# A change to a kernel

A Trainium2 kernel in raw Bass. Each change is traced through the code before it is run; then its result is given, and at the end why.

## The inputs

From the reference program:

~~~python
kernel_name = 'mk_gnn_ffn_d1_gnn_r16_ef57d3'
~~~

The reference program's inputs, by name, type and shape:

~~~text
x: float32 [3125, 256]
src: int32 [53125]
dst: int32 [53125]
edge_type_8: int32 [53125]
L0_gnn_weight: float32 [8, 256, 256]
L0_gnn_bias: float32 [256]
L0_ffn_gate_w: float32 [256, 16]
L0_ffn_gate_b: float32 [16]
L0_ffn_w1: float32 [16, 256, 512]
L0_ffn_w2: float32 [16, 256, 512]
L0_ffn_w3: float32 [16, 512, 256]
~~~

## The kernel

This version passes the check below. Parts that the changes do not touch are left out, as marked.

~~~python
from contextlib import ExitStack
import concourse.bass as bass
from concourse import mybir
F32 = mybir.dt.float32
F32R = mybir.dt.float32r
F16 = mybir.dt.float16
I32 = mybir.dt.int32
ALU = mybir.AluOpType
ACT = mybir.ActivationFunctionType
AX = mybir.AxisListType
P = 128
NODES, DIM, RELS = 3125, 256, 8
EDGES = 53125
EXPERTS, HIDDEN = 16, 512
EPS = 1e-5
KT = DIM // P
HT = HIDDEN // P
TP = 125
TILES = NODES // TP
XN = 6
OWN_ROWS = (11, 13, 16, 18, 20, 22, 24)
LOAD = 5
X_LOADS = TILES // LOAD
SPREAD = ((0, 112), (112, TP))
CE = 125
CHUNKS = EDGES // CE
TC = CHUNKS // TILES
GROUPS = ((0, 3), (3, 6), (6, 9), (9, 12), (12, 15), (15, 17))
NG = len(GROUPS)
HALF = NG // 2
GC = 3
EQ, EJ = 85, CHUNKS // 85
HELD = TC - 1
ODD = TILES // 2
EARLY = TILES + ODD
HOT = NG
HOT_AHEAD = 3
WIN = 32
KEYS = WIN * RELS
SPAN = 280
MAX_OFF = SPAN - WIN
TK = TP * RELS
BK = SPAN * RELS
GEN_W = 5
GEN_N = TP // GEN_W
SCALE = 2.0 ** 11
LOWEST = -3.0e38
NEVER = -30000.0
RO = RELS * DIM
QW = 512
PAIRS = 2 * NODES
SLOT_TILES = (PAIRS + EXPERTS * P) // P
SLOTS = SLOT_TILES * P
DIRECT = 4
OCT = 8
HALF_OCT = OCT // 2
AHEAD = 4
OCTS = -(-(SLOT_TILES + 2 - DIRECT) // OCT)
XS_TILES = OCTS * OCT
ZT = 7
W12 = 2 * KT * HIDDEN
W3 = HT * DIM
YR = 2 * (W12 + W3) // DIM
LAST_PAIRS = 2
FIRST_PART = 21
HOT_TILES = 18
MID_TOKEN = TILES // 2 * TP
E_STEP = 32
# ... lines 69 to 71 left out
def build(nc, x, src, dst, etype, w_rel, b_rel, gate_w, gate_b, w1, w2, w3, out):
    x_tab = nc.dram_tensor("x_tab", (NODES, 2 * DIM), F16, kind="Internal").ap()
    x2_tab = nc.dram_tensor("x2_tab", (NODES, DIM), F32, kind="Internal").ap()
    xs_tab = nc.dram_tensor("xs_tab", (XS_TILES * P, DIM), F32, kind="Internal").ap()
    y_tab = nc.dram_tensor("y_tab", (SLOTS, DIM), F32, kind="Internal").ap()
    with ExitStack() as ctx:
        def sb(name, shape, dt=F32):
            return ctx.enter_context(nc.sbuf_tensor(name, shape, dt))
        def sem(name):
            return ctx.enter_context(nc.semaphore(name))
        ident = sb("ident", [P, P])
        ones = sb("ones", [P, P])
        before = sb("before", [P, P], F16)
# ... lines 85 to 93 left out
        acc = sb("acc", [TP, TILES, DIM])
# ... lines 95 to 134 left out
        TG = [1, TILES, NG]
# ... lines 136 to 155 left out
        TE = [TP, TILES, EXPERTS]
        ET = [TP, EXPERTS, TILES]
# ... lines 158 to 171 left out
        EE = [TP, EXPERTS, EXPERTS]
# ... lines 173 to 223 left out
        wts2 = sb("wts2", [TP, 2, TILES])
# ... lines 225 to 227 left out
        pairs_i = sb("pairs_i", [1, 1], I32)
        early_i = sb("early_i", [1, 1], I32)
        final = sb("final", [1, 1], I32)
        end_i = sb("end_i", [1, 1], I32)
        y1 = x_sb
# ... lines 233 to 236 left out
        ps = ctx.enter_context(nc.psum_tensor("ps", [P, 8, QW], F32))
# ... lines 238 to 293 left out
        tiles_begun = sem("tiles_begun")
# ... lines 295 to 336 left out
        xsT_high = sem("xsT_high")
        xsT_ready = sem("xsT_ready")
        up1_done = sem("up1_done")
        up2_done = sem("up2_done")
        gate_ready = sem("gate_ready")
        hid_ready = sem("hid_ready")
        hid_turned = sem("hid_turned")
        hidT_high = sem("hidT_high")
        hidT_ready = sem("hidT_ready")
        y_done = sem("y_done")
        y_ready = sem("y_ready")
        y_stored = sem("y_stored")
        y_got = [sem(f"y_got{t}") for t in range(TILES)]
        part_done = sem("part_done")
        first_sum = sem("first_sum")
        out_ready = sem("out_ready")
        out_stored = sem("out_stored")
        block = ctx.enter_context(nc.Block())
        WIN_BANK, MSG_BANK, T_BANK, GATE_BANK = (0, 1, 2, 5, 6, 7), 3, 4, 4
        UP_BANK, XS_BANK, HID_BANK, Y_BANK = 0, 2, 3, 4
        SUM_BANK = (5, 6, 7, 0, 1, 2)
        CHOICE_STEPS = 6
        SWEEP_STEPS = 2 * CHOICE_STEPS + 7
        RANK_BANK, LATE_BANK, CODE_BANK, INV_BANK = 0, 2, 6, 5
        tab_stores = -(-SLOT_TILES // ZT)
        def bc(ap, shape, axis):
            return ap.unsqueeze(axis).to_broadcast(shape)
        def buffer(i, n0, n1):
            return sums[:, bass.ds(i % 2, 1), :, :, n0:n1].rearrange("p a k r n -> p (a k r) n")
        def low_hot(k, t):
            n = (t if t < HOT_TILES else t - HOT_TILES) * 2 + k
            return (hot_room if t < HOT_TILES else got_room)[:, n * P:(n + 1) * P]
        rank_at = ps[0:TP, RANK_BANK, 0:FIRST_PART * EXPERTS].rearrange("p (t e) -> p t e", e=EXPERTS)
        late_at = ps[0:TP, LATE_BANK, 0:(TILES + 1 - FIRST_PART) * EXPERTS].rearrange("p (t e) -> p t e", e=EXPERTS)
        def node_tile(i, b, single):
            return nc.s_assert_within(i * single + b, 0, TILES - 1,
                                      skip_runtime_bounds_check_because="single is zero in general sweeps, b in a single one")
        @block.sync
        def _(sp):
            early = src.rearrange("(t c e) -> t c e", c=TC, e=CE)
            sp.dma_start(early_src[0:TILES, :], early[:, HELD, :]).then_inc(early_in, 16)
            sp.dma_start(early_src[TILES:EARLY, :], early[0:2 * ODD, HELD - 1, :].rearrange("(t a) e -> t a e", a=2)[:, 1, :]).then_inc(early_in, 16)
            for n in range(X_LOADS):
                if n == 3:
                    for hbm, rows in ((dst, e_dst), (etype, e_typ), (src, e_src)):
                        sp.dma_start(rows, hbm.rearrange("(q e) -> q e", q=EQ)).then_inc(edges_in, 16)
                t0, t1 = n * LOAD, (n + 1) * LOAD
                rows = x[t0 * TP:t1 * TP, :].rearrange("(t p) d -> p t d", p=TP)
                for p0, p1 in SPREAD:
                    sp.dma_start(acc[p0:p1, t0:t1, :], rows[p0:p1, :, :]).then_inc(batch_moved[n], 16)
            sp.dma_start(bias[:, :], b_rel.rearrange("(a d) -> a d", a=1).to_broadcast([P, DIM])).then_inc(small_in, 16)
            sp.dma_start(gw_sb[:, :, :], gate_w.rearrange("(k p) e -> p k e", p=P)).then_inc(small_in, 16)
# ... lines 389 to 397 left out
            for n in range(tab_stores):
                t0, t1 = n * ZT, min((n + 1) * ZT, SLOT_TILES)
                sp.wait_ge(moved_on, n + 2)
                sp.dma_start(y_tab[t0 * P:t1 * P, :].rearrange("(t p) d -> p t d", p=P),
                             ffn[:, 0:(t1 - t0) * DIM].rearrange("p (t d) -> p t d", d=DIM)).then_inc(tabs_zeroed, 16)
            def load_expert(i, k, e):
                for hbm, at, n in ((w1, 0, KT), (w2, W12 // 2, KT), (w3, W12, HT)):
                    cols = W3 if hbm is w3 else W12 // 2
                    place = raw[:, k, at:at + cols].rearrange("p (k n) -> p k n", k=n)
                    sp.dma_start(place, hbm[bass.ds(e, 1), :, :].rearrange("a (k p) n -> p (a k) n", p=P)).then_inc(raw_in[k], 16)
            sp.wait_ge(counts_ready, 5)
            visits = sp.value_load(n_visits[0:1, 0:1], min_val=TILES, max_val=TILES * TILES * GEN_W)
            most = TILES * TILES * GEN_W
            before = sp.snap(visits // most * (most - TILES), min_val=0, max_val=most - TILES)
            def store_x2(n):
                t0, t1 = n * LOAD, (n + 1) * LOAD
                sp.wait_ge(x2_kept, before + (t1 + 1))
                sp.sem_inc(tiles_begun, 1)
                rows = x2_tab[t0 * TP:t1 * TP, :].rearrange("(t p) d -> p t d", p=TP)
                for p0, p1 in SPREAD:
                    sp.dma_start(rows[p0:p1, :, :], x_sb[p0:p1, t0:t1, :]).then_inc(x2_stored, 16)
# ... lines 419 to 429 left out
            def store_oct(q):
                for n in range(2):
                    sp.wait_ge(oct_got[n], (q + 1) * HALF_OCT * 16)
                    sp.sem_inc(tiles_begun, 1)
                    sp.dma_start(xs_tab[bass.ds((q * 2 + n) * HALF_OCT * P, HALF_OCT * P), :].rearrange("(t p) d -> p t d", p=P),
                                 xg[:, n * HALF_OCT:(n + 1) * HALF_OCT, :]).then_inc(xs_stored, 16)
                    sp.wait_ge(xs_stored, (q * 2 + n + 2) * 16)
                    sp.sem_inc(tiles_begun, 1)
            sp.sem_inc(xs_stored, 16)
            def load_next(e, k):
                sp.wait_ge(split12, e - 1)
                sp.wait_ge(split3, e - 1)
                sp.sem_inc(tiles_begun, 1)
                load_expert(e, k, sp.value_load(order[0:1, bass.ds(e, 1)], min_val=0, max_val=EXPERTS - 1))
            def store_octs(e):
                begin = sp.value_load(oct_end[0:1, bass.ds(e - 1, 1)], min_val=1, max_val=OCTS)
                end = sp.value_load(oct_end[0:1, bass.ds(e, 1)], min_val=1, max_val=OCTS)
                with sp.If(begin < end):
                    with sp.Fori(begin, end) as q:
                        store_oct(q)
# ... lines 450 to 461 left out
            for t in range(TILES):
                sp.wait_ge(out_ready, t + 1)
                sp.dma_start(out[t * TP + p0:t * TP + p1, :], acc[p0:p1, t, :]).then_inc(out_stored, 16)
            sp.wait_ge(out_stored, 2 * TILES * 16)
        @block.gpsimd
        def _(pool):
# ... lines 468 to 481 left out
            def gather_turn(n, turn):
                for g, (c0, c1) in enumerate(GROUPS):
                    pool.wait_ge(group_done, n * NG + g + 1)
                    pool.sem_inc(gathers_begun, 1)
                    for c in range(c0, min(c1, HELD - turn % 2)):
                        col = turn * TC + c
                        nc.gpsimd.indirect_dma_start(
                            got[:, c, :], None, x_tab,
                            bass.IndirectOffsetOnAxis(ap=gidx[:, col:col + 1], axis=0)).then_inc(gathered[g], 16)
# ... lines 491 to 520 left out
            def gather_oct(q):
                pool.wait_ge(xs_stored, (q * 2 + 1) * 16)
                pool.sem_inc(slot_free, 1)
                nc.gpsimd.tensor_copy(oct_idx[:, :], token[:, bass.ds(q * OCT + DIRECT, OCT)]).then_inc(oct_ready, 1)
                pool.wait_ge(oct_ready, q + 1)
                pool.sem_inc(slot_free, 1)
                for u in range(OCT):
                    nc.gpsimd.indirect_dma_start(
                        xg[:, u, :], None, x2_tab,
                        bass.IndirectOffsetOnAxis(ap=oct_idx[:, u:u + 1], axis=0)).then_inc(oct_got[u // HALF_OCT], 16)
# ... lines 531 to 552 left out
            def wait_stored(k, t):
                stored = pool.value_load(need[0:1, k, t:t + 1], min_val=16, max_val=(SLOT_TILES + 1) * 16)
                pool.wait_ge(y_stored, stored)
                pool.sem_inc(slot_free, 1)
# ... lines 557 to 564 left out
            for t in range(TILES):
# ... lines 566 to 570 left out
                if t >= YR:
                    pool.wait_ge(out_ready, t - YR + 1)
                nc.gpsimd.indirect_dma_start(
                    y2[:, t % YR, :], None, y_tab,
                    bass.IndirectOffsetOnAxis(ap=pos2[:, 1, t:t + 1], axis=0)).then_inc(y_got[t], 16)
        @block.scalar
        def _(act):
# ... lines 578 to 583 left out
            def spread_x(n):
                t0, t1 = n * LOAD, (n + 1) * LOAD
                act.wait_ge(stats_done, t1)
                nc.scalar.activation(dev[0:TP, t0:t1], mv[0:TP, t0:t1, 1], ACT.Sqrt, bias=eps[0:TP, 1:2], scale=SCALE ** -2).then_inc(dev_done, 1)
# ... lines 588 to 602 left out
            for n in range(8):
                k, rp = n // 4, n % 4
                act.wait_ge(w_turned, n + 1)
                nc.scalar.copy(wT[:, k, rp * QW:(rp + 1) * QW], ps[:, 5 + n % 3, :]).then_inc(wT_ready, 1)
            def held_rows(v, t, odd=None):
                act.wait_ge(group_done, v * NG + NG)
                act.sem_inc(tiles_begun, 1)
                if odd is not None:
                    col = bass.ds(odd, 1)
                    rows, bias_t, scale_t = odd_held[0:CE, col, :].rearrange("p a d -> p (a d)"), odd_shift[0:CE, col], odd_rstd[0:CE, col]
                    nc.scalar.activation(odd_xn[0:CE, :], rows, ACT.Identity, bias=bias_t, scale=scale_t).then_inc(odd_high, 1)
                    nc.scalar.activation(got[0:CE, HELD - 1, 0:DIM], rows, ACT.Identity, bias=bias_t, scale=scale_t).then_inc(odd_high, 1)
                col = bass.ds(t, 1)
                rows, bias_t, scale_t = held[0:CE, col, :].rearrange("p a d -> p (a d)"), shift_n[0:CE, col], rstd[0:CE, col]
                nc.scalar.activation(held_xn[0:CE, :], rows, ACT.Identity, bias=bias_t, scale=scale_t).then_inc(held_high, 1)
                nc.scalar.activation(got[0:CE, HELD, 0:DIM], rows, ACT.Identity, bias=bias_t, scale=scale_t).then_inc(held_high, 1)
            def clear_sums(v):
                act.wait_ge(tile_summed, v + 1)
                act.sem_inc(tiles_begun, 1)
                nc.scalar.copy(room[:, 0:KT * BK], zero[:, 0:1].to_broadcast([P, KT * BK])).then_inc(sums_clear, 1)
            def clear_tail(i):
                nc.scalar.copy(buffer(i, SPAN - TP, SPAN), zero[:, 0:1].unsqueeze(1).to_broadcast([P, KT * RELS, TP])).then_inc(tail_clear, 1)
            def spread(v):
                act.wait_ge(stats2_done, v + 1)
                nc.scalar.activation(dev2[0:TP, :], mv2[0:TP, 1:2], ACT.Sqrt, bias=eps[0:TP, 0:1]).then_inc(dev2_done, 1)
            def keep_x2(v, i, b):
                tile = node_tile(i, b, single)
                act.wait_ge(xn2_ready, v + 1)
                nc.scalar.copy(x_sb[0:TP, bass.ds(tile, 1), :].rearrange("p a d -> p (a d)"), xn2[0:TP, :]).then_inc(x2_kept, 1)
                act.wait_ge(x2_turned, v + 2)
                act.wait_ge(gate_done, v + 1)
                nc.scalar.copy(x2T[:, :, :], ps[:, T_BANK, 0:KT * TP].rearrange("p (k n) -> p k n", k=KT)).then_inc(x2T_ready, 1)
            def move_on(v, i, groups):
                act.wait_ge(win_added, groups + NG)
                act.sem_inc(tiles_begun, 1)
                act.wait_ge(tile_summed, v + 1)
                act.sem_inc(tiles_begun, 1)
                nc.scalar.copy(buffer(i + 1, 0, SPAN - TP), buffer(i, TP, SPAN)).then_inc(moved_on, 1)
            def clear_old(v, i):
                act.wait_ge(moved_on, v + 2)
                clear_tail(i)
# ... lines 644 to 648 left out
            with act.Fori(0, tiles_n) as b:
                with act.Fori(0, wins_n) as w:
# ... lines 651 to 665 left out
                    clear_old(v0 + 1, 1)
                    with act.Fori(1, ODD) as pair:
                        for at in range(2):
                            i = pair * 2 + at
# ... lines 670 to 680 left out
            def first_weights(k):
                act.wait_ge(raw_in[k], 48)
                nc.scalar.copy(part[:, 2 * k, :], raw[:, k, :]).then_inc(first_high, 1)
            first_weights(1)
            first_weights(0)
# ... lines 686 to 688 left out
            act.wait_ge(inv_hots, 1)
            nc.scalar.copy(upto_tile[:, 0:FIRST_PART - 1, :], rank_at[0:1, 1:, :]).then_inc(upto_kept, 1)
            nc.scalar.copy(upto_tile[:, FIRST_PART - 1:, :], late_at[0:1, :, :]).then_inc(upto_kept, 1)
            nc.scalar.activation(dev2[0:TP, :], mv2[0:TP, 1:2], ACT.Silu).then_inc(silu_loaded, 1)
            def load_xs(j, s):
                act.wait_ge(xs_stored, (j // HALF_OCT + 1) * 16)
                at = nc.s_assert_within(j - DIRECT, 0, XS_TILES - 1, skip_runtime_bounds_check_because="pairs are counted from 1")
                act.dma_start(xs[:, s, :], xs_tab[bass.ds(at * P, P), :]).then_inc(xs_in[s], 16)
            def high_xs(j, s, load=True):
                act.wait_ge(xs_turned, j + 1)
                nc.scalar.copy(xsT[:, 0, :, :], ps[:, XS_BANK, 0:DIM].rearrange("p (k n) -> p k n", k=KT)).then_inc(xsT_high, 1)
                if load:
                    load_xs(j + 2, s)
            def high_hid(j):
                act.wait_ge(hid_turned, j + 1)
                nc.scalar.copy(hidT[:, 0, :, :], ps[:, HID_BANK, :].rearrange("p (k n) -> p k n", k=HT)).then_inc(hidT_high, 1)
            def expert_tile(i, u, first=False, second=False, load=True):
                j = i * 2 + u
                if not first:
                    act.wait_ge(y_done, j)
                    high_hid(j - 1)
                if not first and not second:
                    store_y(j - 2)
                act.wait_ge(up1_done, j + 1)
                act.wait_ge(hid_ready, j)
                nc.scalar.activation(gate, ps[:, UP_BANK, :], ACT.Silu).then_inc(gate_ready, 1)
                act.wait_ge(up2_done, j + 1)
                high_xs(j + 1, 1 - u, load=load and not first)
            def store_y(j):
                act.wait_ge(y_ready, j + 2)
                act.dma_start(y_tab[bass.ds(j * P, P), :], y_sb).then_inc(y_stored, 16)
            act.wait_ge(owner_done, 3)
            act.sem_inc(tiles_begun, 1)
            final_j = act.value_load(final[0:1, 0:1], min_val=EXPERTS - 1, max_val=SLOT_TILES - 1)
            pairs = act.value_load(pairs_i[0:1, 0:1], min_val=EXPERTS // 2, max_val=SLOT_TILES // 2)
            early = act.value_load(early_i[0:1, 0:1], min_val=EXPERTS // 2 - LAST_PAIRS, max_val=SLOT_TILES // 2 - LAST_PAIRS)
            high_xs(0, 0, load=False)
            act.wait_ge(pos_done, 1)
            expert_tile(0, 0, first=True)
            expert_tile(0, 1, second=True)
            with act.Fori(1, early + (LAST_PAIRS - 1)) as i:
                for u in range(2):
                    expert_tile(i, u)
            for u in range(2):
                expert_tile(early + (LAST_PAIRS - 1), u, load=False)
            act.wait_ge(y_done, final_j + 1)
            high_hid(final_j)
            store_y(final_j - 1)
            store_y(final_j)
            act.wait_ge(xs_in[0], pairs * 16)
            act.wait_ge(xs_in[1], pairs * 16)
            act.sem_inc(tiles_begun, 1)
            banks = len(SUM_BANK)
            def keep_sum(t):
                if t >= banks:
                    act.wait_ge(out_ready, t - banks + 1)
                nc.scalar.copy(ps[0:TP, SUM_BANK[t % banks], 0:DIM], acc[:, t, :]).then_inc(first_sum, 1)
            p0, p1 = SPREAD[1]
            for t in range(banks):
                keep_sum(t)
            for t in range(TILES):
                act.wait_ge(out_ready, t + 1)
                if t + banks < TILES:
                    keep_sum(t + banks)
                act.dma_start(out[t * TP + p0:t * TP + p1, :], acc[p0:p1, t, :]).then_inc(out_stored, 16)
            act.wait_ge(y_stored, (pairs * 2 + 1) * 16)
            act.sem_inc(tiles_begun, 1)
        @block.vector
        def _(dve):
            steps = [0]
            def step(ins):
                steps[0] += 1
                ins.then_inc(vec_step, 1)
                dve.wait_ge(vec_step, steps[0])
            for free in (acc_added, logit_done, y_ready):
                dve.sem_inc(free, 1)
            dve.sem_inc(win_added, NG)
            v = nc.vector
            v.memset(eps[:, 0:1], EPS)
            v.memset(eps[:, 1:2], EPS / SCALE ** 2)
            v.memset(pass0[:, :], 0.0)
            v.memset(first_pass[:, :], 1.0)
# ... lines 771 to 777 left out
            v.tensor_copy(lane[:, :], token_i[0:TP, 2 * TILES:])
            v.memset(token[:, SLOT_TILES:], 0)
            v.memset(size_key[:, 0:2], 0.0)
            dve.wait_ge(early_turned, 1)
# ... lines 782 to 787 left out
            def statistics(n):
                t0, t1 = n * LOAD, (n + 1) * LOAD
                dve.wait_ge(batch_moved[n], 2 * 16)
                for t in range(t0, t1):
                    v.bn_stats(stat[0:TP, t, :], acc[:, t, :]).then_inc(stats_raw, 1)
                for t in range(t0, t1):
                    dve.wait_ge(stats_raw, t + 1)
                    v.bn_aggr(mv[0:TP, t, :], stat[0:TP, t, :]).then_inc(stats_done, 1)
            def scales(n):
                t0, t1 = n * LOAD, (n + 1) * LOAD
                dve.wait_ge(dev_done, n + 1)
                v.reciprocal(rstd[0:TP, t0:t1], dev[0:TP, t0:t1]).then_inc(rstd_raw, 1)
                dve.wait_ge(rstd_raw, n + 1)
                v.scalar_tensor_tensor(out=shift_n[0:TP, t0:t1], in0=mv[0:TP, t0:t1, 0], scalar=-1.0, in1=rstd[0:TP, t0:t1],
                                       op0=ALU.mult, op1=ALU.mult).then_inc(rstd_done, 1)
            def own_row(t):
                dve.wait_ge(rstd_done, t // LOAD + 1)
                dve.wait_ge(row_low, t - XN + 1)
                v.tensor_scalar(xn[0:TP, t % XN, :], acc[:, t, :], rstd[0:TP, t:t + 1], shift_n[0:TP, t:t + 1],
                                ALU.mult, ALU.add).then_inc(xn_own, 1)
            def low_row(t):
                if t + 1 in OWN_ROWS and (t + 1) % LOAD:
                    own_row(t + 1)
                if t in OWN_ROWS:
                    if t % LOAD == 0:
                        own_row(t)
                    dve.wait_ge(xn_own, OWN_ROWS.index(t) + 1)
                else:
                    dve.wait_ge(xn_ready, t + 1 - sum(n < t for n in OWN_ROWS))
                dve.wait_ge(row_high, t + 1)
                row = got[0:TP, t % (3 * LOAD), :]
                v.tensor_tensor(row[:, DIM:], xn[0:TP, t % XN, :], row[:, 0:DIM], ALU.subtract).then_inc(row_low, 1)
            def edge_keys():
                dve.wait_ge(edges_in, 3 * 16)
                step(v.tensor_copy(dst_f, e_dst))
                v.scalar_tensor_tensor(out=key_f, in0=dst_f, scalar=float(RELS), in1=e_typ, op0=ALU.mult, op1=ALU.add)
                v.tensor_copy(src_f, e_src)
                by_chunk = dst_f.rearrange("p (j e) -> p j e", j=EJ)
                v.tensor_reduce(ends[:, 0, :], by_chunk, AX.X, ALU.min)
                v.tensor_reduce(ends[:, 1, :], by_chunk, AX.X, ALU.max).then_inc(edge_rows, 1)
# ... lines 828 to 908 left out
            def held_low(n):
                dve.wait_ge(held_high, (n + 1) * 2)
                v.tensor_tensor(got[0:CE, HELD, DIM:], held_xn[0:CE, :], got[0:CE, HELD, 0:DIM], ALU.subtract).then_inc(held_ready, 1)
            def odd_low(n):
                dve.wait_ge(odd_high, (n + 1) * 2)
                v.tensor_tensor(got[0:CE, HELD - 1, DIM:], odd_xn[0:CE, :], got[0:CE, HELD - 1, 0:DIM], ALU.subtract).then_inc(odd_ready, 1)
            def one_hots(turn, g):
                for c in range(*GROUPS[g]):
                    made = v.tensor_scalar(hot[0:CE, g % HOT, c - GROUPS[g][0], :], key_row[0:CE, :], pass0[0:CE, 0:1],
                                           drel[0:CE, bass.ds(turn * TC + c, 1)], ALU.add, ALU.is_equal)
                made.then_inc(hot_ready, 1)
            def offsets(turn, half):
                return dve.value_load(packed_i[0:1, bass.ds(turn * 2 + half, 1)], min_val=0, max_val=2 ** 24 - 1)
            second_reg = dve.alloc_register("second_half")
            def add_window(v0, turn, g, w, i, offs):
                n = (v0 + turn) * NG + g
                off = ((offs >> (8 * (g % HALF))) & 255) + w * GEN_N
                off = nc.s_assert_within(off, 0, MAX_OFF,
                                         skip_runtime_bounds_check_because="offs is zero in general sweeps, w in a single one")
                dve.wait_ge(group_done, n + NG + 1)
                dve.wait_ge(win_added, n + NG)
                window = sums[:, bass.ds(i % 2, 1), :, :, bass.ds(off, WIN)].rearrange("p a k r n -> p (a k r) n")
                v.tensor_tensor(window, window, ps[:, WIN_BANK[g], :].rearrange("p (q n) -> p q n", n=WIN), ALU.add).then_inc(win_added, 1)
            def buffer_moved(visit_now):
                dve.wait_ge(moved_on, visit_now + 1)
                dve.wait_ge(tail_clear, visit_now + 1)
            def tile_at(table, tile):
                return table[0:TP, bass.ds(tile, 1), :].rearrange("p a d -> p (a d)")
            def add_tile(n, tile, bank=MSG_BANK):
                dve.wait_ge(tile_summed, n + 2)
                v.scalar_tensor_tensor(out=tile_at(acc, tile), in0=ps[0:TP, bank, 0:DIM], scalar=1.0 / SCALE, in1=tile_at(acc, tile),
                                       op0=ALU.mult, op1=ALU.add).then_inc(acc_added, 1)
                dve.wait_ge(acc_added, n + 2)
                dve.sem_inc(stats2_begun, 1)
                v.bn_stats(stat2[0:TP, :], tile_at(acc, tile)).then_inc(stats2_raw, 1)
                dve.wait_ge(stats2_raw, n + 1)
                dve.sem_inc(stats2_begun, 1)
                v.bn_aggr(mv2[0:TP, :], stat2[0:TP, :]).then_inc(stats2_done, 1)
            def normalize2(n, tile):
                dve.wait_ge(dev2_done, n + 1)
                v.reciprocal(rstd2[0:TP, :], dev2[0:TP, :]).then_inc(rstd2_done, 1)
                dve.wait_ge(rstd2_done, n + 1)
                dve.wait_ge(x2_kept, n + 1)
                dve.wait_ge(x2_turned, n + 1)
                v.tensor_scalar(xn2[0:TP, :], tile_at(acc, tile), mv2[0:TP, 0:1], rstd2[0:TP, 0:1],
                                ALU.subtract, ALU.mult).then_inc(xn2_ready, 1)
            def add_gate_bias(n, tile):
                dve.wait_ge(gate_done, n + 2)
                v.tensor_tensor(tile_at(logit, tile), ps[0:TP, GATE_BANK, 0:EXPERTS], gb_sb[0:TP, :], ALU.add).then_inc(logit_done, 1)
            def in_sweep(sweep):
                count = [0]
                def then(ins):
                    count[0] += 1
                    ins.then_inc(choice_step, 1)
                    dve.wait_ge(choice_step, sweep * SWEEP_STEPS + count[0])
                    dve.sem_inc(stats2_begun, 1)
                return then
# ... lines 966 to 992 left out
            def low_hots(t0, t1):
                for t in range(t0, t1):
                    for k in range(2):
                        last = v.tensor_scalar(low_hot(k, t), lane_row[0:TP, :], low_f[:, k, t:t + 1], value[:, t:t + 1],
                                               ALU.is_equal, ALU.mult)
                return last
            def add_bias(n):
                rows = acc[:, n * LOAD:(n + 1) * LOAD, :]
                v.scalar_tensor_tensor(out=rows, in0=bc(bias_ps, [TP, LOAD, DIM], 1), scalar=first_pass[0:TP, 0:1],
                                       in1=rows, op0=ALU.mult, op1=ALU.add).then_inc(bias_added, 1)
            def turn(v0, i, b, w, parts=True, norm=True, last=False, then=None, odd=None):
                groups = [(i, g) for g in range(HALF, NG)] + ([] if last else [(i + 1, g) for g in range(HALF)])
                coming = groups[HOT_AHEAD:]
# ... lines 1006 to 1117 left out
            step(v.tensor_reduce(code_at[:, :], e_code[:, :], AX.X, ALU.add))
            v.tensor_scalar(code_diag[:, :], ident[0:TP, 0:SLOT_TILES], code_at[:, 0:1], None, ALU.mult).then_inc(own_summed, 1)
            lanes(FIRST_PART, TILES, step)
            dve.wait_ge(code_spread, 1)
            step(v.tensor_copy(code_row[:, :], ps[0:TP, CODE_BANK, 0:SLOT_TILES]))
            PAIR = [TP, TILES, SLOT_TILES]
# ... lines 1124 to 1129 left out
            v.tensor_scalar(first_idx[:, :], ps[:, INV_BANK, 0:DIRECT], float(MID_TOKEN), None, ALU.add).then_inc(token_done, 1)
            v.tensor_scalar(token[:, 0:SLOT_TILES], ps[:, INV_BANK, 0:SLOT_TILES], float(MID_TOKEN), None, ALU.add).then_inc(token_done, 1)
            dve.wait_ge(own_turned, 1)
            v.tensor_scalar(owner[:, 0:SLOT_TILES], ps[0:1, UP_BANK + 1, 0:SLOT_TILES], -1.0, None, ALU.add).then_inc(owner_done, 1)
            step(v.tensor_reduce(half_f[:, :], t_incl[0:1, :], AX.X, ALU.max))
            step(v.tensor_scalar(end_i[:, :], half_f[:, :], 1.0, None, ALU.add))
            step(v.tensor_scalar(pairs_i[:, :], end_i[:, :], 1, None, ALU.logical_shift_right))
            step(v.tensor_copy(half_f[:, :], pairs_i[:, :]))
            v.tensor_scalar(early_i[:, :], half_f[:, :], float(-LAST_PAIRS), None, ALU.add)
            v.memset(owner[:, SLOT_TILES:], 0).then_inc(owner_done, 1)
            v.tensor_scalar(final[:, :], half_f[:, :], 2.0, -1.0, ALU.mult, ALU.add).then_inc(owner_done, 1)
            def split_first(k, which):
                dve.wait_ge(first_high, 2)
                for at, cols, done in which:
                    v.tensor_tensor(part[:, 2 * k + 1, at:at + cols], raw[:, k, at:at + cols],
                                    part[:, 2 * k, at:at + cols].bitcast(F32), ALU.subtract).then_inc(done, 1)
            UP_PARTS, DOWN_PART = (0, W12, split12), (W12, W3, split3)
            split_first(0, (UP_PARTS,))
            dve.wait_ge(owner_done, 3)
            def positions():
                for hot_k in (hot1, hot2):
                    step(v.tensor_tensor(hot_k, hot_k, bc(t_off[:, :], TE, 1), ALU.mult))
                for k, hot_k in enumerate((hot1, hot2)):
                    step(v.tensor_reduce(pos_f[:, k, :], hot_k, AX.X, ALU.add))
                step(v.tensor_tensor(pos_f[:, :, :], pos_f[:, :, :], high_i[:, :, :], ALU.add))
                v.scalar_tensor_tensor(out=pos_f[:, :, :], in0=pos_f[:, :, :], scalar=float(P), in1=low_f[:, :, :],
                                       op0=ALU.mult, op1=ALU.add).then_inc(pos_done, 1)
                dve.wait_ge(pos_done, 1)
            SQUARE = [1, EXPERTS, EXPERTS]
            e_row = iota[0:1, 0:EXPERTS]
            def order_tables():
                dve.wait_ge(tail_clear, visits + 1)
                dve.sem_inc(stats2_begun, 1)
                step(v.tensor_reduce(rank[:, :], smaller[0:1, :, :], AX.X, ALU.add))
                step(v.tensor_tensor(same, bc(rank[:, :], SQUARE, 1), bc(e_row, SQUARE, 2), ALU.is_equal))
                step(v.tensor_tensor(below_1, same, bc(e_row, SQUARE, 1), ALU.mult))
                step(v.tensor_reduce(order_f[:, :], below_1, AX.X, ALU.add))
                v.tensor_copy(order[:, :], order_f[:, :]).then_inc(order_done, 1)
            def oct_tables():
                step(v.tensor_tensor(below_1, same, bc(t_incl[0:1, :], SQUARE, 1), ALU.mult))
                step(v.tensor_reduce(t_rank[:, :], below_1, AX.X, ALU.add))
                v.tensor_copy(t_end[:, :], t_rank[:, :])
                v.tensor_scalar(oct_f[:, EXPERTS - 1:], half_f[:, :], 2.0, float(OCT - DIRECT), ALU.mult, ALU.add)
                step(v.tensor_scalar(oct_f[:, 0:EXPERTS - 1], t_rank[:, 0:EXPERTS - 1], float(OCT - DIRECT + AHEAD), float(OCT), ALU.add, ALU.max))
                step(v.tensor_scalar(oct_f[:, 0:EXPERTS - 1], oct_f[:, 0:EXPERTS - 1], oct_f[:, EXPERTS - 1:], None, ALU.min))
                step(v.tensor_copy(oct_r[:, :], oct_f[:, :]))
                step(v.tensor_scalar(oct_end[:, :], oct_r[:, :], OCT.bit_length() - 1, None, ALU.logical_shift_right))
                v.memset(oct_end[:, 0:2], 1).then_inc(owner_done, 1)
            def low_xs(j):
                dve.wait_ge(xsT_high, j + 1)
                v.tensor_tensor(xsT[:, 1, :, :], ps[:, XS_BANK, 0:DIM].rearrange("p (k n) -> p k n", k=KT),
                                xsT[:, 0, :, :].bitcast(F32), ALU.subtract).then_inc(xsT_ready, 1)
            def copy_y(j):
                dve.wait_ge(y_done, j + 2)
                dve.wait_ge(y_stored, (j + 1) * 16)
                v.tensor_copy(y_sb, ps[:, Y_BANK, 0:DIM]).then_inc(y_ready, 1)
            def low_hid(j):
                dve.wait_ge(hidT_high, j + 1)
                v.tensor_tensor(hidT[:, 1, :, :], ps[:, HID_BANK, :].rearrange("p (k n) -> p k n", k=HT),
                                hidT[:, 0, :, :].bitcast(F32), ALU.subtract).then_inc(hidT_ready, 1)
            def expert_tile(i, u, first=False):
                j = i * 2 + u
                if not first:
                    low_hid(j - 1)
                dve.wait_ge(gate_ready, j + 1)
                dve.wait_ge(up2_done, j + 1)
                dve.wait_ge(hid_turned, j)
                v.tensor_tensor(hid, gate, ps[:, UP_BANK + 1, :], ALU.mult).then_inc(hid_ready, 1)
                low_xs(j + 1)
                if not first:
                    copy_y(j - 1)
            final_j = dve.value_load(final[0:1, 0:1], min_val=0, max_val=SLOT_TILES - 1)
            pairs = dve.value_load(pairs_i[0:1, 0:1], min_val=EXPERTS // 2, max_val=SLOT_TILES // 2)
            low_xs(0)
            order_tables()
            positions()
            split_first(0, (DOWN_PART,))
            oct_tables()
            expert_tile(0, 0, first=True)
            split_first(1, (UP_PARTS, DOWN_PART))
            expert_tile(0, 1)
            dve.wait_ge(upto_kept, 2)
            TILE_ROW = [1, TILES, EXPERTS]
            for k in range(2):
                step(v.tensor_tensor(mine, upto_tile, bc(same[:, EXPERTS - 2 + k, :], TILE_ROW, 1), ALU.mult))
                step(v.tensor_reduce(upto[:, k, :], mine, AX.X, ALU.add))
            expert_tile(1, 0)
            v.tensor_tensor(low_hi[:, 0, :], pos_f[:, 0, :], pos_f[:, 1, :], ALU.min)
            v.tensor_tensor(low_hi[:, 1, :], pos_f[:, 0, :], pos_f[:, 1, :], ALU.max)
            step(v.tensor_tensor(is_low[:, 0, :], pos_f[:, 0, :], pos_f[:, 1, :], ALU.is_lt))
            step(v.tensor_scalar(is_low[:, 1, :], is_low[:, 0, :], -1.0, 1.0, ALU.mult, ALU.add))
            dve.wait_ge(exp_done, 1)
            step(v.tensor_scalar(wsum[:, :], wts[:, 1, :], 1.0, None, ALU.add))
            step(v.reciprocal(wts[:, 0, :], wsum[:, :]))
            step(v.tensor_tensor(wts[:, 1, :], wts[:, 1, :], wts[:, 0, :], ALU.mult))
            for k in range(2):
                v.tensor_tensor(wts2[:, k, :], wts[:, 0, :], is_low[:, k, :], ALU.mult)
                step(v.tensor_tensor(mtx[:, :], wts[:, 1, :], is_low[:, 1 - k, :], ALU.mult))
                step(v.tensor_tensor(wts2[:, k, :], wts2[:, k, :], mtx[:, :], ALU.add))
            expert_tile(1, 1)
            step(v.tensor_scalar(upto_i[:, :, :], upto[:, :, :], float(P - 1), None, ALU.add))
            step(v.tensor_scalar(upto_i[:, :, :], upto_i[:, :, :], P.bit_length() - 1, None, ALU.logical_shift_right))
            for k in range(2):
                step(v.tensor_scalar(upto[:, k, :], upto_i[:, k, :], t_rank[:, EXPERTS - 3 + k:EXPERTS - 2 + k], 1.0, ALU.add, ALU.add))
            step(v.tensor_scalar(need[:, :, :], upto[:, :, :], 16.0, None, ALU.mult))
            v.tensor_copy(pos2[0:TP, :, :], low_hi[:, :, :]).then_inc(pos2_done, 1)
            expert_tile(2, 0)
            expert_tile(2, 1)
            def add_first(t):
                dve.wait_ge(y_got[t], 16)
                dve.wait_ge(first_sum, t + 1)
                at = ps[0:TP, SUM_BANK[t % len(SUM_BANK)], 0:DIM]
                v.scalar_tensor_tensor(out=at, in0=y1[0:TP, t, :], scalar=wts2[:, 0, t:t + 1],
                                       in1=at, op0=ALU.mult, op1=ALU.add).then_inc(part_done, 1)
            with dve.Fori(3, pairs) as i:
                for u in range(2):
                    expert_tile(i, u)
            def add_second(t):
                dve.wait_ge(part_done, t + 1)
                dve.wait_ge(y_got[t], 2 * 16)
                v.scalar_tensor_tensor(out=acc[:, t, :], in0=y2[0:TP, t % YR, :], scalar=wts2[:, 1, t:t + 1],
                                       in1=ps[0:TP, SUM_BANK[t % len(SUM_BANK)], 0:DIM], op0=ALU.mult, op1=ALU.add).then_inc(out_ready, 1)
            low_hid(final_j)
            copy_y(final_j)
            ahead = len(SUM_BANK) - 2
            for t in range(ahead):
                add_first(t)
            for t in range(TILES):
                if t + ahead < TILES:
                    add_first(t + ahead)
                add_second(t)
        @block.tensor
        def _(pe):
            for free in (tile_summed, x2_turned, gate_done, y_done):
                pe.sem_inc(free, 1)
            pe.sem_inc(group_done, NG)
            mm = nc.tensor.matmul
            PE_ONLY = bass.OrderedEngineSet([pe.engine])
            pe.wait_ge(const_ready, 2)
            pe.wait_ge(early_rows, 1)
            nc.tensor.transpose(ps[0:CE, T_BANK, 0:EARLY], early_f, ident[0:EARLY, 0:EARLY]).then_inc(early_turned, 1)
            pe.wait_ge(edge_rows, 1)
            for j in range(EJ):
                out_cols = slice(j * EQ, (j + 1) * EQ)
                for bank, rows in ((0, src_f), (1, key_f)):
                    nc.tensor.transpose(ps[0:CE, bank, out_cols], rows[:, j * CE:(j + 1) * CE], ident[0:EQ, 0:EQ])
                for n in range(2):
                    last = nc.tensor.transpose(ps[0:1, 2 + n, out_cols], ends[:, n, j:j + 1], ident[0:EQ, 0:EQ])
            last.then_inc(edges_turned, 1)
            def turn_weights(n):
                k, rp = n // 4, n % 4
                for a in range(4):
                    last = nc.tensor.transpose(ps[:, 5 + n % 3, a * P:(a + 1) * P], w_raw[:, rp * 4 + a, k * P:(k + 1) * P], ident[:, :])
                last.then_inc(w_turned, 1)
# ... lines 1284 to 1286 left out
            for n in range(8):
                if n >= 3:
                    pe.wait_ge(wT_ready, n - 2)
                turn_weights(n)
            def window(v0, turn, g, sweep=0, pair=0, odd=False):
                c0, c1 = GROUPS[g]
                pe.wait_ge(win_added, (v0 + turn) * NG + g + 1)
# ... lines 1294 to 1302 left out
                for k in range(KT):
                    for c in range(c0, c1):
                        for a in range(2):
                            last = mm(ps[:, WIN_BANK[g], k * KEYS:(k + 1) * KEYS], got[0:CE, c, a * DIM + k * P:a * DIM + (k + 1) * P],
                                      hot[0:CE, g % HOT, c - c0, :], start=(c == c0 and a == 0), stop=(c == c1 - 1 and a == 1))
                last.then_inc(group_done, 1)
            def messages(n, at, groups, bank=MSG_BANK, between=None):
                pe.wait_ge(win_added, groups + NG)
                pe.wait_ge(acc_added, n + 1)
                for k in range(KT):
                    if k == 1 and between is not None:
                        turn_x2(between)
                    for r in range(RELS):
                        last = mm(ps[:, bank, 0:DIM], sums[:, at, k, r, 0:P],
                                  wT[:, k, r * DIM:(r + 1) * DIM],
                                  start=(r == 0 and k == 0), stop=(r == RELS - 1 and k == KT - 1))
                last.then_inc(tile_summed, 1)
# ... lines 1320 to 1332 left out
            def turn_x2(n):
                pe.wait_ge(xn2_ready, n + 1)
                pe.wait_ge(logit_done, n + 1)
                for k in range(KT):
                    last = nc.tensor.transpose(ps[:, T_BANK, k * TP:(k + 1) * TP], xn2[0:TP, k * P:(k + 1) * P], ident[0:TP, 0:TP])
                last.then_inc(x2_turned, 1)
            def gate_logits(n):
                pe.wait_ge(x2T_ready, n + 1)
                for k in range(KT):
                    last = mm(ps[0:TP, GATE_BANK, 0:EXPERTS], x2T[:, k, :], gw_sb[:, k, :], start=(k == 0), stop=(k == KT - 1))
                last.then_inc(gate_done, 1)
# ... lines 1344 to 1356 left out
                    def turn(i, at, pair, norm=True):
                        window(v0, i, 3)
                        window(v0, i, 4)
                        window(v0, i, 5, sweep, pair, odd=at == 1)
                        if norm:
                            turn_x2(v0 + i - 2)
                        window(v0, i + 1, 0)
                        if norm:
                            gate_logits(v0 + i - 2)
                        messages(v0 + i - 1, 1 - at, (v0 + i) * NG + HALF)
                        window(v0, i + 1, 1)
                        window(v0, i + 1, 2)
# ... lines 1369 to 1388 left out
            pe.wait_ge(own_summed, 1)
            mm(ps[0:TP, CODE_BANK, 0:SLOT_TILES], ones_h[0:TP, 0:TP], code_diag[:, :], start=True, stop=True).then_inc(code_spread, 1)
            nc.tensor.transpose(ps[0:1, UP_BANK + 1, 0:TP], own_at[:, 0:1], ident[0:TP, 0:TP]).then_inc(own_turned, 1)
            by_hots = ([(k, t) for k in range(2) for t in range(HOT_TILES)] + [(k, t) for k in range(2) for t in range(HOT_TILES, TILES)])
# ... lines 1393 to 1401 left out
            pe.wait_ge(owner_done, 3)
            def turn_xs(i, u, direct=False):
                if direct:
                    pe.wait_ge(xs_first[2 * i + u], 16)
                else:
                    pe.wait_ge(xs_in[u], (i + u) * 16)
                rows = xs_ahead if direct and i else xs
                for k in range(KT):
                    last = nc.tensor.transpose(ps[:, XS_BANK, k * P:(k + 1) * P], rows[:, u, k * P:(k + 1) * P], ident[:, :])
                last.then_inc(xs_turned, 1)
            PARTS = ((0, 0), (0, 1), (1, 0))
            def place(e):
                return pe.snap(e % 2 * 2, min_val=0, max_val=2)
            def down(j, e):
                at = place(e)
                pe.wait_ge(split3, e + 1)
                pe.wait_ge(y_ready, j + 1)
                pe.wait_ge(hidT_ready, j + 1)
                for k in range(HT):
                    for a, b in PARTS:
                        last = mm(ps[:, Y_BANK, 0:DIM], hidT[:, a, k, :],
                                  part3[:, bass.ds(at + b, 1), k, :].rearrange("p a n -> p (a n)"),
                                  start=(k == 0 and a + b == 0), stop=(k == HT - 1 and a == 1))
                last.then_inc(y_done, 1)
# ... lines 1426 to 1429 left out
            def owner_at(register, j):
                pe.reg_load(loaded, owner[0:1, bass.ds(j, 1)])
                pe.reg_alu(register, loaded, 0, ALU.max)
            def up(j, at, w, done):
                for k in range(KT):
                    for a, b in PARTS:
                        last = mm(ps[:, UP_BANK + w, :], xsT[:, a, k, :],
                                  part12[:, bass.ds(at + b, 1), w, k, :].rearrange("p a n -> p (a n)"),
                                  start=(k == 0 and a + b == 0), stop=(k == KT - 1 and a == 1))
                last.then_inc(done, 1)
            def turn_hid(j):
                pe.wait_ge(hid_ready, j + 1)
                for k in range(HT):
                    last = nc.tensor.transpose(ps[:, HID_BANK, k * P:(k + 1) * P], hid[:, k * P:(k + 1) * P], ident[:, :])
                last.then_inc(hid_turned, 1)
            def expert_tile(i, u, first=False, direct=False):
                j = i * 2 + u
                if not first:
                    turn_hid(j - 1)
                e = pe.snap(this, min_val=0, max_val=EXPERTS - 1)
                at = place(e)
                pe.wait_ge(split12, e + 1)
                pe.wait_ge(gate_ready, j)
                pe.wait_ge(xsT_ready, j + 1)
                up(j, at, 0, up1_done)
                up(j, at, 1, up2_done)
                owner_at(coming, j + 1)
                turn_xs(i + u, 1 - u, direct=direct)
                if not first:
                    down(j - 1, pe.snap(prev, min_val=0, max_val=EXPERTS - 1))
                pe.reg_mov(prev, this)
                pe.reg_mov(this, coming)
# ... lines 1462 to 1474 left out
_INS = ["x", "src", "dst", "edge_type_8", "L0_gnn_weight", "L0_gnn_bias", "L0_ffn_gate_w", "L0_ffn_gate_b",
        "L0_ffn_w1", "L0_ffn_w2", "L0_ffn_w3"]
def kernel(**inputs):
# ... lines 1478 to 1482 left out
    for name in _INS:
        a = np.ascontiguousarray(inputs[name])
        arrays[f"in_{name}"] = a
        args.append(nc.dram_tensor(f"in_{name}", a.shape, mybir.dt.from_np(a.dtype), kind="ExternalInput").ap())
    out = nc.dram_tensor("out", (NODES, DIM), F32, kind="ExternalOutput").ap()
# ... lines 1488 to 1490 left out
~~~

## The check

Each version is built for the chip and then run in the instruction-level simulator with its race detector on. The run must end, and the outputs must be finite and agree with the reference within bounds. A version can fail by a data race, a semaphore race, a deadlock, NaN or inf, wrong values, a read of memory that it has not written, or a refusal by the build. The simulator fills memory that was never written with NaN and refuses most reads of bytes that still belong to an earlier tile. The race detector takes semaphore waits and drains, with what follows from them, as order. Queue order serves between TensorE's matmuls and transposes, except in the row-tile case below; on another engine it does not order a compute instruction's write after an earlier compute instruction's read, whatever the distance. It also counts as data races, when nothing orders them, two engines on one PSUM bank and 32-partition quadrant, reads included; two matmuls from different row tiles of one tiling mode into one bank and quadrant; and two Pool instructions in which different Q7 cores both read or both write the same 16 partitions, the cores being counted from each operand's start partition. A wait on an engine's compute instruction covers its earlier compute instructions. Most reads of SBUF or PSUM bytes last written under another tensor's name are refused, padding included.

## Change 1, to the kernel above

~~~diff
--- before.py
+++ after.py
@@ -355,6 +355,8 @@
         WIN_BANK, MSG_BANK, T_BANK, GATE_BANK = (0, 1, 2, 5, 6, 7), 3, 4, 4
         UP_BANK, XS_BANK, HID_BANK, Y_BANK = 0, 2, 3, 4
         SUM_BANK = (5, 6, 7, 0, 1, 2)
+        SUMS = 2 * len(SUM_BANK)
+        SOON_SUMS = 3
         CHOICE_STEPS = 6
         SWEEP_STEPS = 2 * CHOICE_STEPS + 7
         RANK_BANK, LATE_BANK, CODE_BANK, INV_BANK = 0, 2, 6, 5
@@ -363,6 +365,9 @@
             return ap.unsqueeze(axis).to_broadcast(shape)
         def buffer(i, n0, n1):
             return sums[:, bass.ds(i % 2, 1), :, :, n0:n1].rearrange("p a k r n -> p (a k r) n")
+        def sum_at(t):
+            n = t % SUMS
+            return ps[0:TP, SUM_BANK[n // 2], n % 2 * DIM:(n % 2 + 1) * DIM]
         def low_hot(k, t):
             n = (t if t < HOT_TILES else t - HOT_TILES) * 2 + k
             return (hot_room if t < HOT_TILES else got_room)[:, n * P:(n + 1) * P]
@@ -714,6 +719,10 @@
                 nc.scalar.activation(gate, ps[:, UP_BANK, :], ACT.Silu).then_inc(gate_ready, 1)
                 act.wait_ge(up2_done, j + 1)
                 high_xs(j + 1, 1 - u, load=load and not first)
+            def keep_sum(t):
+                if t >= SUMS:
+                    act.wait_ge(out_ready, t - SUMS + 1)
+                nc.scalar.copy(sum_at(t), acc[:, t, :]).then_inc(first_sum, 1)
             def store_y(j):
                 act.wait_ge(y_ready, j + 2)
                 act.dma_start(y_tab[bass.ds(j * P, P), :], y_sb).then_inc(y_stored, 16)
@@ -730,26 +739,27 @@
                 for u in range(2):
                     expert_tile(i, u)
             for u in range(2):
+                for t in range(u * SOON_SUMS, (u + 1) * SOON_SUMS):
+                    keep_sum(t)
                 expert_tile(early + (LAST_PAIRS - 1), u, load=False)
             act.wait_ge(y_done, final_j + 1)
             high_hid(final_j)
             store_y(final_j - 1)
+            act.wait_ge(hid_ready, final_j + 1)
+            act.sem_inc(tiles_begun, 1)
+            act.wait_ge(xsT_ready, final_j + 2)
+            act.sem_inc(tiles_begun, 1)
+            for t in range(2 * SOON_SUMS, SUMS):
+                keep_sum(t)
             store_y(final_j)
             act.wait_ge(xs_in[0], pairs * 16)
             act.wait_ge(xs_in[1], pairs * 16)
             act.sem_inc(tiles_begun, 1)
-            banks = len(SUM_BANK)
-            def keep_sum(t):
-                if t >= banks:
-                    act.wait_ge(out_ready, t - banks + 1)
-                nc.scalar.copy(ps[0:TP, SUM_BANK[t % banks], 0:DIM], acc[:, t, :]).then_inc(first_sum, 1)
             p0, p1 = SPREAD[1]
-            for t in range(banks):
-                keep_sum(t)
             for t in range(TILES):
                 act.wait_ge(out_ready, t + 1)
-                if t + banks < TILES:
-                    keep_sum(t + banks)
+                if t + SUMS < TILES:
+                    keep_sum(t + SUMS)
                 act.dma_start(out[t * TP + p0:t * TP + p1, :], acc[p0:p1, t, :]).then_inc(out_stored, 16)
             act.wait_ge(y_stored, (pairs * 2 + 1) * 16)
             act.sem_inc(tiles_begun, 1)
@@ -1187,10 +1197,12 @@
                 dve.wait_ge(hidT_high, j + 1)
                 v.tensor_tensor(hidT[:, 1, :, :], ps[:, HID_BANK, :].rearrange("p (k n) -> p k n", k=HT),
                                 hidT[:, 0, :, :].bitcast(F32), ALU.subtract).then_inc(hidT_ready, 1)
-            def expert_tile(i, u, first=False):
+            def expert_tile(i, u, first=False, firsts=()):
                 j = i * 2 + u
                 if not first:
                     low_hid(j - 1)
+                    for t in firsts:
+                        add_first(t)
                 dve.wait_ge(gate_ready, j + 1)
                 dve.wait_ge(up2_done, j + 1)
                 dve.wait_ge(hid_turned, j)
@@ -1238,24 +1250,26 @@
             def add_first(t):
                 dve.wait_ge(y_got[t], 16)
                 dve.wait_ge(first_sum, t + 1)
-                at = ps[0:TP, SUM_BANK[t % len(SUM_BANK)], 0:DIM]
-                v.scalar_tensor_tensor(out=at, in0=y1[0:TP, t, :], scalar=wts2[:, 0, t:t + 1],
-                                       in1=at, op0=ALU.mult, op1=ALU.add).then_inc(part_done, 1)
-            with dve.Fori(3, pairs) as i:
+                v.scalar_tensor_tensor(out=sum_at(t), in0=y1[0:TP, t, :], scalar=wts2[:, 0, t:t + 1],
+                                       in1=sum_at(t), op0=ALU.mult, op1=ALU.add).then_inc(part_done, 1)
+            with dve.Fori(3, pairs - 1) as i:
                 for u in range(2):
                     expert_tile(i, u)
+            for u in range(2):
+                expert_tile(pairs - 1, u, firsts=range(u * SOON_SUMS, (u + 1) * SOON_SUMS))
             def add_second(t):
                 dve.wait_ge(part_done, t + 1)
                 dve.wait_ge(y_got[t], 2 * 16)
                 v.scalar_tensor_tensor(out=acc[:, t, :], in0=y2[0:TP, t % YR, :], scalar=wts2[:, 1, t:t + 1],
-                                       in1=ps[0:TP, SUM_BANK[t % len(SUM_BANK)], 0:DIM], op0=ALU.mult, op1=ALU.add).then_inc(out_ready, 1)
+                                       in1=sum_at(t), op0=ALU.mult, op1=ALU.add).then_inc(out_ready, 1)
             low_hid(final_j)
+            for t in range(2 * SOON_SUMS, SUMS - 1):
+                add_first(t)
             copy_y(final_j)
-            ahead = len(SUM_BANK) - 2
-            for t in range(ahead):
-                add_first(t)
+            add_first(SUMS - 1)
+            ahead = SUMS - 2
             for t in range(TILES):
-                if t + ahead < TILES:
+                if SUMS <= t + ahead < TILES:
                     add_first(t + ahead)
                 add_second(t)
         @block.tensor
~~~

### Trace

**Step 1. The diff, hunk by hunk.**
- Constants: `SUMS = 2 * len(SUM_BANK)` = 12 and `SOON_SUMS = 3`.
- `sum_at(t)`: half a bank, `SUM_BANK[n // 2]`, columns `n % 2 * 256` onward, partitions 0 to 124.
- ACT: `keep_sum` moves up, with its wait now `out_ready >= t - 11`.
- ACT tail: sums 0-2 and 3-5 are copied before the two tiles of the last pair. Sums 6-11 follow `store_y(final_j - 1)`, behind new waits on `hid_ready` and `xsT_ready`. The output loop keeps `t + 12`.
- DVE `expert_tile`: gains `firsts`, run after `low_hid(j - 1)`.
- DVE tail: the loop ends at `pairs - 1`, and the last pair is peeled with firsts 0-2 and 3-5. Firsts 6-10 come before `copy_y(final_j)` and 11 after it, with `ahead` = 10. `add_second` reads `sum_at(t)`.

**Step 2. Slot map.** With `SUM_BANK = (5, 6, 7, 0, 1, 2)`, sums 0,1 are in bank 5; 2,3 in bank 6; 4,5 in bank 7; 6,7 in bank 0; 8,9 in bank 1; 10,11 in bank 2. Sums 12,13 return to bank 5. Each sum is 256 fp32 = 1 KiB, so two fill the 2 KiB bank exactly. All are in bounds. The old code gave each live sum its own bank; now neighbours share one, in all four quadrants.

**Step 3. Operand rules and names.** `scalar_tensor_tensor` has in0 in SBUF (`y1`), in1 in PSUM and an fp32 output in PSUM: one PSUM tensor input, which is legal. `add_first` is defined after `expert_tile` but before the first call with a nonempty `firsts`. The names resolve.

**Step 4. Indices of the last pair.** ACT's `early + (LAST_PAIRS - 1)` should equal `pairs - 1`, since `early_i` is `half_f - 2`. It does. DVE runs pairs 0, 1, 2, then 3 to `pairs - 2`, then `pairs - 1`; `pairs` is at least 8. Tile counts are unchanged. Let j = 2(pairs - 1), so `final_j` = j + 1.

**Step 5. Do sums 0-2 collide with firsts 0-2?** ACT issues `keep_sum(0..2)`, then `high_hid(j - 1)`, which raises `hidT_high` to j. DVE's `low_hid(j - 1)` does `dve.wait_ge(hidT_high, j)` before `add_first(0)`. A wait on an engine's compute instruction covers its earlier compute instructions, so all three copies are complete. This is closed, although the `first_sum >= 1` wait alone would not have been enough.

**Step 6. Do sums 3-5 collide with firsts 0-2?** `keep_sum(3)` writes bank 6 and `add_first(2)` reads and writes bank 6. ACT's waits between `keep_sum(2)` and `keep_sum(3)` are those of tile j:
- `y_done >= j`.
- `hid_turned >= j`.
- `y_ready >= j`, which is `copy_y(j - 2)`, from DVE tile j - 1.
- `up1_done >= j + 1`.
- `hid_ready >= j`, the product of tile j - 1.
- `up2_done >= j + 1`.
- `xs_turned >= j + 2`.

On PE these rest on `hid_ready >= j`, `gate_ready >= j` and `xsT_ready >= j + 1` (`low_xs(j)`, from DVE tile j - 1), plus the weight and load semaphores. The weight splitting past the first experts is in left-out lines, but no split is printed in DVE tile j.

DVE's `add_first(2)` comes after `low_hid(j - 1)` and before the increment of `hid_ready` to j + 1. None of ACT's listed waits needs that increment. In the other direction, `add_first(2)` waits for `first_sum >= 3`, while `keep_sum(3)` makes it 4. The two are unordered on bank 6.

**Step 7. Sums 6-11 against firsts 6-10.** ACT waits `hid_ready >= final_j + 1` and `xsT_ready >= final_j + 2`, which clear DVE's reads of banks 1 and 2. Bank 0's last reader is ACT's own `gate` activation. So the old contents are released, bank 0's by the `hid_ready` wait too, since DVE's `hid` product waits for `gate_ready >= final_j + 1` first.

Within a pair, `add_first(6)` waits `first_sum >= 7`, which `keep_sum(6)` meets. `keep_sum(7)` then writes the other half of bank 0 with no wait between. DVE's `low_hid(final_j)` waits on `high_hid(final_j)`, which precedes `keep_sum(6..11)`, so it does not cover them. Sums 8,9 in bank 1 repeat the pattern.

**Step 8. The output loop.** `keep_sum(12)` waits `out_ready >= 1`, that is, for `add_second(0)`. It writes the first half of bank 5. At t = 1 DVE skips `add_first(11)` because 11 < `SUMS`, then issues `add_second(1)`, which reads the second half of bank 5. Its waits are `part_done >= 2` and `y_got[1] >= 32`; neither involves `keep_sum(12)`. So ACT's write and DVE's read on bank 5 are both released and unordered. The middle pair at t = 6 does the same: `keep_sum(18)` (bank 0) needs `out_ready >= 7`, while `add_second(7)` reads bank 0. The last such case is `keep_sum(24)`, slot 0 in bank 5, which waits `out_ready >= 13` while `add_second(13)` reads slot 1 of bank 5.

**Step 9. Is sharing a bank at disjoint bytes a fault?** The Trainium skill's PSUM page says ScalarE and VectorE accesses to one bank × quadrant collide even at disjoint columns, with wrong reads and dropped writes. It asks for guarding by bank × quadrant, not by address. The check counts this as a data race. Partitions 0-124 touch every quadrant in both accesses.

**Step 10. Can the early firsts deadlock?** DVE blocks in tile j on `y_got[0..2]`. By then tiles up to j - 2 can be stored without further DVE work. `need[0, 0, t]` reaches at most the end of the expert ranked second to last. The largest holds at least 6250/16, about 391 pairs, which is 4 tiles. So, if the largest is the one ranked last, at most total - 4 tiles are needed, against j - 1 = 2·pairs - 3 ≥ total - 3 available. In that case the printed counts close this. The order of Pool's y1 gathers is in left-out lines and stays undecided.

**Step 11. Old contents of banks 5-7.** `INV_BANK` 5 and `CODE_BANK` 6 are last read by DVE before `owner_done` increments, and ACT waits `owner_done >= 3`. The printed PE expert code uses banks 0 to 4 only. This closes.

**Step 12. Weighing.** The build should accept the kernel. The earliest fault is `keep_sum(3)` against `add_first(2)` on bank 6. The same kind recurs at `keep_sum(7)` with `add_first(6)`, and at `keep_sum(12)` with `add_second(1)`. The last needs no left-out line and is missing its order on every schedule. The values themselves would be right in a run without collisions. The forecast is a PSUM bank race between ScalarE and VectorE.

Verdict before the run: it fails with a data race (chance of passing: 4 in 100).

### Result

The version failed with a data race.

~~~text
PsumBankConflict: PSUM bank conflict (core 0): Activation WRITE(ps) and the earlier DVE WRITE(ps) both use PSUM bank 6, partitions 0-31, and nothing orders them: the earlier instruction is DVE instruction #1390 and engine Activation is only synchronized with DVE instructions through #1386.
Prior Instruction I-6501 : DVE TensorScalarPtr wait:S[first_sum]>=3 out=[dt.float32@ps_set+3072:[[4096, 125], [1, 256]]] in=[dt.float32@x_sb_set+512:[[6400, 125], [1, 256]], dt.float32@wts2_set+2:[[50, 125], [1, 1]], dt.float32@ps_set+3072:[[4096, 125], [1, 256]]] op0=AluOpType.mult reverse0=False op1=AluOpType.add reverse1=False apply_transpose=False is_tensor_scalar_addr=False is_scalar_tensor_tensor=True is_tensor_tensor_scan=False negate_second_output=False  update:S[part_done]++1
Current Instruction I-3932 : ACT TensorCopy out=[dt.float32@ps_set+3328:[[4096, 125], [1, 256]]] in=[dt.float32@acc_set+768:[[6400, 125], [1, 256]]]  update:S[first_sum]++1
~~~

## Trying a fix

Step 6 found it: DVE #1390, waiting `first_sum>=3`, is `add_first(2)`; the Activation copy is `keep_sum(3)`, synchronized only through #1386, on bank 6. Repair: copy sums 0-5 before the last pair, and make `first_sum` and `out_ready` waits bank-wide for steps 7 and 8.

~~~diff
--- before.py
+++ after.py
@@ -722,5 +722,5 @@
             def keep_sum(t):
                 if t >= SUMS:
-                    act.wait_ge(out_ready, t - SUMS + 1)
+                    act.wait_ge(out_ready, t // 2 * 2 - SUMS + 2)
                 nc.scalar.copy(sum_at(t), acc[:, t, :]).then_inc(first_sum, 1)
             def store_y(j):
@@ -739,7 +739,7 @@
                 for u in range(2):
                     expert_tile(i, u)
+            for t in range(2 * SOON_SUMS):
+                keep_sum(t)
             for u in range(2):
-                for t in range(u * SOON_SUMS, (u + 1) * SOON_SUMS):
-                    keep_sum(t)
                 expert_tile(early + (LAST_PAIRS - 1), u, load=False)
             act.wait_ge(y_done, final_j + 1)
@@ -1250,5 +1250,5 @@
             def add_first(t):
                 dve.wait_ge(y_got[t], 16)
-                dve.wait_ge(first_sum, t + 1)
+                dve.wait_ge(first_sum, min(t // 2 * 2 + 2, TILES))
                 v.scalar_tensor_tensor(out=sum_at(t), in0=y1[0:TP, t, :], scalar=wts2[:, 0, t:t + 1],
                                        in1=sum_at(t), op0=ALU.mult, op1=ALU.add).then_inc(part_done, 1)
~~~

Each add now follows both copies into its bank, and each refill follows both old sums' `add_second`. The new risk is a cycle: `add_first(12)` needs `keep_sum(13)`, which needs `out_ready >= 2`, already given by `add_second(1)`; `add_first(24)` needs `first_sum` 25, whose copy needs `out_ready` 14, given before it. Both close. The order of the y1 gathers in left-out lines remains the main doubt, and it is likely sound. Chance of passing: 86 in 100.

The patched version ran through, but was refused by a rule of the check.

~~~text
negative_wait: it waits on a semaphore against a negative constant, or a register that may be negative, for which a chip waits for ever: leave such a wait out: ['DVE_tmp_6489', 'DVE_tmp_6502', 'DVE_tmp_6513', 'DVE_tmp_6537']
~~~

### A second try, on top of the first

The first fault is gone: the run went through, and a rule that it hid now shows. The message names four DVE registers and no lines. Likely they are the wait counts of the peeled last pair. With `expert_tile(pairs - 1, u, ...)`, j is 2·pairs - 2 + u, so `low_hid`, `gate_ready` and `y_stored` wait for 2·pairs - 2, 2·pairs - 1 and 16 times such values. `pairs` is at least 8, so none is negative in fact, but each is formed by a subtraction from a register. ACT peels the same pair from `early`, which is `pairs - 2`, with only positive offsets. A repair has to form DVE's counts that way: load `early_i`, already complete after `owner_done >= 3`, in place of `pairs`, and use it for the loop end too.

~~~diff
--- before.py
+++ after.py
@@ -1212,5 +1212,5 @@
                     copy_y(j - 1)
             final_j = dve.value_load(final[0:1, 0:1], min_val=0, max_val=SLOT_TILES - 1)
-            pairs = dve.value_load(pairs_i[0:1, 0:1], min_val=EXPERTS // 2, max_val=SLOT_TILES // 2)
+            early = dve.value_load(early_i[0:1, 0:1], min_val=EXPERTS // 2 - LAST_PAIRS, max_val=SLOT_TILES // 2 - LAST_PAIRS)
             low_xs(0)
             order_tables()
@@ -1253,9 +1253,9 @@
                 v.scalar_tensor_tensor(out=sum_at(t), in0=y1[0:TP, t, :], scalar=wts2[:, 0, t:t + 1],
                                        in1=sum_at(t), op0=ALU.mult, op1=ALU.add).then_inc(part_done, 1)
-            with dve.Fori(3, pairs - 1) as i:
+            with dve.Fori(3, early + (LAST_PAIRS - 1)) as i:
                 for u in range(2):
                     expert_tile(i, u)
             for u in range(2):
-                expert_tile(pairs - 1, u, firsts=range(u * SOON_SUMS, (u + 1) * SOON_SUMS))
+                expert_tile(early + (LAST_PAIRS - 1), u, firsts=range(u * SOON_SUMS, (u + 1) * SOON_SUMS))
             def add_second(t):
                 dve.wait_ge(part_done, t + 1)
~~~

With `early` at least 6, j becomes 2·early + 2 + u, and every wait count of the peeled pair has a positive offset, as in ACT's passing code. The loop still covers pairs 3 to `pairs - 2`. No order changes, so the races stay closed. The remaining risk is that the four registers come from other expressions, or that a left-out DVE line uses `pairs`; the printed lines point against both. Chance of passing: 88 in 100.

The patched version passed the check.

The run confirms that the patched waits clear the bank races and that the `early` counts satisfy the rule on waits; the patched version was not run on a chip. The first diff cures the race. The second leaves every wait count at the same value, since `early` is `pairs - 2` and no count was ever negative, so it only satisfies the check. Copies 3 to 5 no longer fall between the last two tiles; the `first_sum` wait alone appears to order them, but no run tested one hunk alone. The first try rested on left-out lines for the order of the y1 gathers, and the second on no left-out DVE line using `pairs`.

## Why change 1 failed

The deciding rule, in the check and on the Trainium skill's PSUM page, is that ScalarE and VectorE must be ordered per bank and quadrant, disjoint columns included. Before the change each live sum had a bank to itself, so the per-sum waits on `first_sum` and `out_ready` were also per-bank waits.

On a chip an overlap could corrupt reads or drop writes; whether these two overlap in time was not run.

The second fault falls under another rule of the check: a wait's count must not be a register that may be negative. The old DVE loop ran to `pairs` on its own index, from 3 up, so no wait count was formed by subtracting from a loaded register, as the peeled pair's were.

The trace in hindsight. The forecast was right about the race. Step 6 decided it, and step 9 supplied the rule that disjoint halves still conflict. The races of steps 7 and 8 (`keep_sum(7)` with `add_first(6)`, `keep_sum(12)` with `add_second(1)`) follow from the code but were not reported by the first run; the patched version orders both pairs. The trace did not foresee the refusal of the wait counts: step 4 checked that `pairs` is at least 8, not how DVE forms counts from it. Step 10 left the order of Pool's gathers open, and step 6 the left-out weight semaphores; the message's #1386 settles the latter. The patched version keeps the same early firsts and finishes, which clears the deadlock doubt in the simulator for that version.

To carry over. When a change packs two PSUM values into one bank and quadrant, recheck every per-value semaphore between two engines as one for that bank and quadrant: the copy of one half must be ordered with another engine's work on the other half, both at first fill and at each refill. When it peels a loop's end, form each wait count so that the check cannot take it for negative, for example from a loaded base with offsets of zero or more.
